# A change to a kernel

A Trainium2 kernel in raw Bass. Each change is traced through the code before it is run; then its result is given, and at the end why.

## The inputs

From the reference program:

~~~python
kernel_name = 'mk_flamingo_gated_d1_seqx_r8_644ce1'
~~~

The reference program's inputs, by name, type and shape:

~~~text
x: float32 [32, 64, 128]
ctx_1024: float32 [32, 64, 128]
itok_BxS2_0_99: int32 [32, 64]
g_xattn: float32 [1]
g_ffn: float32 [1]
L0_xattn_Wq: float32 [128, 128]
L0_xattn_Wk: float32 [128, 128]
L0_xattn_Wv: float32 [128, 128]
L0_xattn_Wo: float32 [128, 128]
L0_xattn_bo: float32 [128]
L0_ffn_router_weight: float32 [16, 128]
L0_ffn_router_bias: float32 [16]
L0_ffn_w_gate: float32 [16, 64, 128]
L0_ffn_w_up: float32 [16, 64, 128]
L0_ffn_w_down: float32 [16, 128, 64]
~~~

## The kernel

This version passes the check below. Parts that the changes do not touch are left out, as marked.

~~~python
from contextlib import ExitStack
import numpy as np
import concourse.bass as bass
from concourse import mybir
F32 = mybir.dt.float32
F32R = mybir.dt.float32r
BF16 = mybir.dt.bfloat16
I32 = mybir.dt.int32
ALU = mybir.AluOpType
ACT = mybir.ActivationFunctionType
AX = mybir.AxisListType
P = 128
B, S, D = 32, 64, 128
H, HD = 16, 8
E, I = 16, 64
NT = B * S // P
HH = H // 2
HP = H // 2
EP = E // 2
GT = 4
NG = NT // GT
NU = NT // 2
UN = 2 * P
ROUTE_STEPS = 39
LOOP_FROM, LOOP_TO = 3, NU - 2
GN = GT * P
NEG = -1000000000.0
NPIECE = 3
X_CHUNKS = [(0, 2), (2, 4), (4, 6), (6, 10), (10, NT)]
TOKEN_CHUNKS = [(0, 2), (2, 6), (6, NT)]
LN_EPS = 1e-5
SM_SCALE = float(1.0 / np.sqrt(HD))
GROUPS, PER_GROUP, TOP_K = 4, 4, 4
LAG = 3
RING = LAG + 1
FILL = 6
ROUTED_SCALE = 2.5
def neg_pieces():
    rest, out = np.float32(NEG), []
    for _ in range(NPIECE):
        piece = (rest.reshape(1).view(np.uint32) & np.uint32(0xFFFF0000)).view(np.float32)[0]
        out.append(piece)
        rest = np.float32(rest - piece)
    assert rest == 0
    return out
# ... lines 46 to 57 left out
    before = np.broadcast_to((j < g).astype(np.float32), (P, GROUPS, GROUPS))
    after = np.broadcast_to((j > g).astype(np.float32), (P, GROUPS, GROUPS))
# ... lines 60 to 62 left out
def build(nc, a, out):
    ctx = ExitStack()
    with ctx:
        def sb(name, shape, dt=F32):
            return ctx.enter_context(nc.sbuf_tensor(name, shape, dt))
        def sem(name):
            return ctx.enter_context(nc.semaphore(name))
        def split(buf, widths):
            ends = np.cumsum(widths).tolist()
            return [buf[:, e - w:e] for e, w in zip(ends, widths)]
        tables = sb("tables", [P, P + HH + 1 + 2 * GROUPS * GROUPS])
# ... lines 74 to 81 left out
        rows = sb("rows", [P, P + E + 2])
        bo_rows, rbias, gates = split(rows, [P, E, 2])
        tgates = sb("tgates", [P, 2])
# ... lines 85 to 97 left out
        x1_all = sb("x1_all", [P, NT, D])
# ... lines 99 to 103 left out
        keys_tok = sb("keys_tok", [P, NT, 2, S], I32)
# ... lines 105 to 155 left out
        comb_parts = sb("comb_parts", [P, GT, 2, E])
        combT = sb("combT", [P, NG * GN], F32R)
        silu_g = sb("silu_g", [P, 2, GN])
        gu = sb("gu", [P, 2, GN])
        hid = sb("hid", [P, 2, GN])
        hid_hi = sb("hid_hi", [P, RING, GN], F32R)
        hid_lo = sb("hid_lo", [P, RING, GN], F32R)
        yT = sb("yT", [P, GN])
        y_out = sb("y_out", [P, NT, D])
        ps = [ctx.enter_context(nc.psum_tensor(f"ps_scores{i}", [P, 2, 512], F32)) for i in range(2)]
        ps_pT = [ctx.enter_context(nc.psum_tensor(f"ps_pT{i}", [P, 4, P], F32)) for i in range(2)]
        ps_front = ctx.enter_context(nc.psum_tensor("ps_front", [P, 512], F32))
        ps_back = ctx.enter_context(nc.psum_tensor("ps_back", [P, 512], F32))
        f_xT, f_kT = ps_front[:, 0:UN], ps_front[:, UN:2 * UN]
        f_v, f_qT = ps_front[:, 0:UN], ps_front[:, UN:2 * UN]
        ps_gate = [ps[0][:, 0, :], ps[0][:, 1, :]]
        ps_up = [ps[1][:, 0, :], ps[1][:, 1, :]]
        ps_comb = [ps_pT[0][:, :, :].rearrange("p a b -> p (a b)"), ps_pT[1][:, :, :].rearrange("p a b -> p (a b)")]
        ps_yT, ps_turned = ps_front, ps_back
        ld_tables, ld_wk, ld_w, ld_mask, ld_mask_rest, ld_rows, ld_back = (
            sem("ld_tables"), sem("ld_wk"), sem("ld_w"), sem("ld_mask"), sem("ld_mask_rest"), sem("ld_rows"), sem("ld_back"))
        ld_moe, ld_wd = sem("ld_moe"), sem("ld_wd")
        ld_x = [sem(f"ld_x{c}") for c in range(len(X_CHUNKS))]
        ld_ctx_k, ld_ctx_v = sem("ld_ctx_k"), sem("ld_ctx_v")
        half_set, q_zeroed, v_set, combT_zeroed = sem("half_set"), sem("q_zeroed"), sem("v_set"), sem("combT_zeroed")
        chain = sem("chain")
        var1_ready, rstd1_ready = sem("var1_ready"), sem("rstd1_ready")
        keep_ready, ones_set, neg_ready, tanh_ready, gbo_ready = (
            sem("keep_ready"), sem("ones_set"), sem("neg_ready"), sem("tanh_ready"), sem("gbo_ready"))
        xh_ready, xk_done, xT_ready, kT_ready, k_exp_ready, first_k_exp = (
            sem("xh_ready"), sem("xk_done"), sem("xT_ready"), sem("kT_ready"), sem("k_exp_ready"), sem("first_k_exp"))
        qv_done, q_ready, v_ready, xbo_ready = sem("qv_done"), sem("q_ready"), sem("v_ready"), sem("xbo_ready")
        scores_done, max_ready, sub_ready, probs_ready = (
            sem("scores_done"), sem("max_ready"), sem("sub_ready"), sem("probs_ready"))
        pT_done, pT_ready = sem("pT_done"), sem("pT_ready")
        pv_done, oT_ready, o_turned, o_inv_ready, o_tok_ready = (
            sem("pv_done"), sem("oT_ready"), sem("o_turned"), sem("o_inv_ready"), sem("o_tok_ready"))
        on_turned, onT_ready, wo_done, x1_ready = sem("on_turned"), sem("onT_ready"), sem("wo_done"), sem("x1_ready")
        st2_ready, mv2_ready, var2_ready, rstd2_ready, xh2_ready = (
            sem("st2_ready"), sem("mv2_ready"), sem("var2_ready"), sem("rstd2_ready"), sem("xh2_ready"))
        x2_turned, x2T_ready, x2hi_ready, x2lo_ready, logits_done, elog_ready = (
            sem("x2_turned"), sem("x2T_ready"), sem("x2hi_ready"), sem("x2lo_ready"), sem("logits_done"), sem("elog_ready"))
        whi_ready, wlo_ready = sem("whi_ready"), sem("wlo_ready")
        parts_ready, parts_turned, combT_ready = sem("parts_ready"), sem("parts_turned"), sem("combT_ready")
        gate_done, up_done, comb_done, silu_ready, gu_ready, hid_ready, down_done = (
            sem("gate_done"), sem("up_done"), sem("comb_done"), sem("silu_ready"), sem("gu_ready"),
            sem("hid_ready"), sem("down_done"))
        hid_hi_ready, hid_lo_ready = sem("hid_hi_ready"), sem("hid_lo_ready")
        yT_ready, y_turned, y_ready, y_sent = sem("yT_ready"), sem("y_turned"), sem("y_ready"), sem("y_sent")
        route_step = sem("route_step")
        x_dram = a["x"].rearrange("b s d -> (b s) d").rearrange("(t p) d -> p t d", p=P)
        out_dram = out.rearrange("b s d -> (b s) d").rearrange("(t p) d -> p t d", p=P)
        ctx_dram = a["ctxT"]
        def v_pair(w, h2):
            return w[:, :].rearrange("p (n h d) -> p n h d", h=2, d=HD)[:, :, h2, :]
        block = ctx.enter_context(nc.Block())
        def pipeline(eng, step):
            for u in range(-1, LOOP_FROM):
                step(u)
            with eng.Fori(LOOP_FROM, LOOP_TO) as u:
                step(u)
            for u in range(LOOP_TO, NU + 3):
                step(u)
        def live(u, d):
            return not isinstance(u, int) or 0 <= u + d < NU
        def step_is(u, k):
            return isinstance(u, int) and u == k
        def past(t, k):
            return not isinstance(t, int) or t >= k
        def unit_tiles(u):
            return bass.ds(2 * u, 2)
        def tile_of(buf, u, j):
            return buf[:, bass.ds(2 * u + j, 1), :].squeeze(1)
        def flat(ap):
            return ap.rearrange("p t d -> p (t d)")
        @block.sync
        def _(sp):
            def load_x(c):
                a_, b_ = X_CHUNKS[c]
                sp.dma_start(x_all[:, a_:b_, :], x_dram[:, a_:b_, :]).then_inc(ld_x[c], 16)
            load_x(0)
            def unit_ctx(u):
                return ctx_dram[:, bass.ds(UN * u, UN)].rearrange("d (t p) -> d t p", t=2)
            def step(u):
                if live(u, 1):
                    if past(u, 0):
                        sp.wait_ge(xk_done, u + 1)
                    sp.dma_start(ctx_k[:, :, :], unit_ctx(u + 1)).then_inc(ld_ctx_k, 16)
                if step_is(u, -1):
                    sp.dma_start(tables[:, :], a["c_tables"]).then_inc(ld_tables, 16)
                    for c in range(1, len(X_CHUNKS)):
                        load_x(c)
                    sp.dma_start(w_back[:, :], a["w_back"]).then_inc(ld_back, 16)
                if live(u, 0):
                    if past(u, 1):
                        sp.wait_ge(qv_done, u + 1)
                    sp.dma_start(ctx_v[:, :, :], unit_ctx(u)).then_inc(ld_ctx_v, 16)
                if step_is(u, 0):
                    sp.dma_start(wg_f[:, :], a["wgT"]).then_inc(ld_moe, 16)
                    sp.dma_start(wu_f[:, :], a["wuT"]).then_inc(ld_moe, 16)
                    sp.dma_start(expert_rows_f[:, :, :], a["c_expert_rows"].rearrange("p (q c) -> p q c", q=EP)
                                 ).then_inc(ld_moe, 16)
                    sp.dma_start(wd_f[:, :, :], a["wdT"].rearrange("(q p) d -> p q d", p=P)).then_inc(ld_wd, 16)
            pipeline(sp, step)
            with sp.Fori(0, NG) as g:
                sp.wait_ge(y_ready, g + 1)
                sp.dma_start(out_dram[:, bass.ds(GT * g, GT), :], y_out[:, bass.ds(GT * g, GT), :]).then_inc(y_sent, 16)
            sp.wait_ge(y_sent, 16 * NG)
        @block.scalar
        def _(act):
            act.dma_start(wk[:, :], a["wk"]).then_inc(ld_wk, 16)
            act.dma_start(w_qv[:, :], a["w_qv"]).then_inc(ld_w, 16)
            keys_flat = keys_tok[:, :, :, :].rearrange("p t b k -> p (t b k)")
            act.dma_start(keys_flat[:, 0:UN], a["itok"][0:1, 0:UN].partition_broadcast(P)).then_inc(ld_mask, 16)
            act.dma_start(keys_flat[:, UN:B * S], a["itok"][0:1, UN:B * S].partition_broadcast(P)).then_inc(ld_mask_rest, 16)
            act.dma_start(rows[:, :], a["rows"].partition_broadcast(P)).then_inc(ld_rows, 16)
            def exp_half(u, j, h):
                n = 4 * u + 2 * j + h + 1
                act.wait_ge(sub_ready, n)
                if past(u, 1):
                    act.wait_ge(pT_done, n - 4)
                nc.scalar.activation(probs[:, j, 512 * h:512 * h + 512],
                                     flat(s_sub[:, j, HH * h:HH * h + HH, :]),
                                     ACT.Exp, scale=SM_SCALE).then_inc(probs_ready, 1)
            def probs_out(u, j, h):
                act.wait_ge(pT_done, 4 * u + 2 * j + h + 1)
                if past(u, 1):
                    act.wait_ge(pv_done, u)
                nc.scalar.copy(pT[:, j, 4 * h:4 * h + 4, :], ps_pT[h][:, :, :]).then_inc(pT_ready, 1)
            def q_out(u, j):
                if past(u, 0):
                    act.wait_ge(scores_done, 4 * u + 2 * j + 2)
                for half in range(2):
                    r = slice(64 * half, 64 * half + 64)
                    nc.scalar.copy(q_blk[r, j, :, 64 * half:64 * half + 64],
                                   f_qT[r, P * j:P * j + P].rearrange("p (b q) -> p b q", b=2)).then_inc(q_ready, 1)
            def step(u):
# ... lines 293 to 312 left out
                if live(u, 1):
                    act.wait_ge(xk_done, u + 2)
                    if past(u, 0):
                        act.wait_ge(qv_done, u + 1)
                    nc.scalar.copy(xT[:, :], f_xT).then_inc(xT_ready, 1)
                    if step_is(u, 0):
                        act.wait_ge(ld_moe, 16 * 3)
                        nc.scalar.copy(wg_hi[:, :], wg_f[:, :]).then_inc(whi_ready, 1)
                        nc.scalar.copy(expert_rows[:, :, :], expert_rows_f[:, :, :]).then_inc(whi_ready, 1)
                if live(u, -1):
                    act.wait_ge(pv_done, u)
                    nc.scalar.copy(flat(oT[:, :, :]), ps_back[:, :]).then_inc(oT_ready, 1)
                if step_is(u, NU):
                    act.wait_ge(combT_zeroed, 1)
                    weights_out(0, ps_front)
                    silu(0, 2)
                if live(u, 1):
# ... lines 330 to 333 left out
                    if step_is(u, 0):
                        nc.scalar.copy(wu_hi[:, :], wu_f[:, :]).then_inc(whi_ready, 1)
                    if step_is(u, 1):
                        act.wait_ge(ld_wd, 16)
                        nc.scalar.copy(wd_hi[:, :, :], wd_f[:, :, :]).then_inc(whi_ready, 1)
                if live(u, -1):
                    act.wait_ge(on_turned, u)
                    nc.scalar.copy(flat(onT[:, :, :]), ps_back[:, 0:UN]).then_inc(onT_ready, 1)
                if step_is(u, NU):
                    hid_high(0, 0)
# ... lines 344 to 359 left out
                if live(u, -2):
                    act.wait_ge(x2_turned, u - 1)
                    if live(u, -3):
                        act.wait_ge(logits_done, u - 2)
                        act.wait_ge(x2lo_ready, u - 2)
                    nc.scalar.copy(x2T[:, :], ps_back[:, 0:UN]).then_inc(x2T_ready, 1)
                    act.wait_ge(x2T_ready, u - 1)
                    nc.scalar.copy(x2_hi[:, bass.ds(UN * (u - 2), UN)], x2T[:, :]).then_inc(x2hi_ready, 1)
                if step_is(u, NU):
                    hid_high(0, 1)
                if step_is(u, NU + 1):
                    hid_high(0, 3)
                if step_is(u, -1):
                    act.wait_ge(ld_rows, 16)
                    nc.scalar.activation(tgates[:, :], gates[:, :], ACT.Tanh).then_inc(tanh_ready, 1)
            def weights_out(g, bank):
                act.wait_ge(parts_turned, g + 1)
                nc.scalar.copy(combT[0:2 * E, bass.ds(GN * g, GN)], bank[0:2 * E, :]).then_inc(combT_ready, 1)
            def silu(g, q):
                n = EP * g + q
                act.wait_ge(gate_done, n + 1)
                if past(n, 2):
                    act.wait_ge(gu_ready, n - 1)
                nc.scalar.activation(silu_g[:, q % 2, :], ps_gate[q % 2], ACT.Silu).then_inc(silu_ready, 1)
            def hid_high(g, q):
                n = EP * g + q
                act.wait_ge(hid_ready, n + 1)
                if past(n, RING):
                    act.wait_ge(down_done, n - RING + 1)
                nc.scalar.copy(hid_hi[:, q % RING, :], hid[:, q % 2, :]).then_inc(hid_hi_ready, 1)
            def yT_out(g):
                act.wait_ge(down_done, EP * (g + 1))
                if past(g, 1):
                    act.wait_ge(y_turned, g)
                nc.scalar.copy(yT[:, :], ps_yT[:, :]).then_inc(yT_ready, 1)
            pipeline(act, step)
            for q in range(FILL, EP - 1):
                silu(0, q)
                hid_high(0, q - 1)
            late_logits = exp_logit[:, NT - GT:NT, :]
            act.wait_ge(elog_ready, NU)
            nc.scalar.activation(late_logits, late_logits, ACT.Exp, scale=-1.0).then_inc(elog_ready, 1)
            silu(0, EP - 1)
            hid_high(0, EP - 2)
            def group(g):
                for q in range(EP):
                    if q == LAG:
                        yT_out(g - 1)
                    silu(g, q)
                    if q == 0:
                        weights_out(g, ps_turned)
                        hid_high(g - 1, EP - 1)
                    else:
                        hid_high(g, q - 1)
            group(1)
            with act.Fori(2, NG) as g:
                group(g)
            hid_high(NG - 1, EP - 1)
            yT_out(NG - 1)
        @block.gpsimd
        def _(pool):
            nc.gpsimd.memset(minus_half[:, :], -0.5).then_inc(half_set, 1)
            nc.gpsimd.memset(ones[:, :], 1.0).then_inc(ones_set, 1)
            nc.gpsimd.memset(v_blk[:, :, :, :], 0.0).then_inc(v_set, 1)
            pool.wait_ge(v_set, 1)
            nc.gpsimd.memset(v_blk[0:64, :, :, 16:17], 1.0).then_inc(v_set, 1)
            nc.gpsimd.memset(v_blk[64:128, :, :, 17:18], 1.0).then_inc(v_set, 1)
            pool.wait_ge(v_set, 3)
            nc.gpsimd.memset(q_blk[:, :, :, :], 0.0).then_inc(q_zeroed, 1)
            pool.wait_ge(half_set, 1)
            def rstd1_of(c):
                pool.wait_ge(var1_ready, c + 1)
                k = slice(*X_CHUNKS[c])
                nc.gpsimd.tensor_tensor(rstd1[:, k], var1[:, k], minus_half[:, k], ALU.pow).then_inc(rstd1_ready, 1)
            def weights_lo(k):
                pool.wait_ge(whi_ready, (1, 3, 4)[k // 2])
                w = slice(512 * (k % 2), 512 * (k % 2) + 512)
                f, hi, lo = ((wg_f[:, w], wg_hi[:, w], wg_lo[:, w]), (wu_f[:, w], wu_hi[:, w], wu_lo[:, w]),
                             (flat(wd_f[:, :, :])[:, w], flat(wd_hi[:, :, :])[:, w], flat(wd_lo[:, :, :])[:, w]))[k // 2]
                nc.gpsimd.tensor_tensor(lo, f, hi.bitcast(F32), ALU.subtract).then_inc(wlo_ready, 1)
            def hid_low(g, q):
                n = EP * g + q
                pool.wait_ge(hid_hi_ready, n + 1)
                if past(n, RING):
                    pool.wait_ge(down_done, n - RING + 1)
                nc.gpsimd.tensor_tensor(hid_lo[:, q % RING, :], hid[:, q % 2, :], hid_hi[:, q % RING, :].bitcast(F32),
                                        ALU.subtract).then_inc(hid_lo_ready, 1)
            def expand(u, j):
                if past(u, 0):
                    pool.wait_ge(scores_done, 4 * u + 2 * j + 2)
                nc.gpsimd.tensor_tensor(k_exp[:, j, :, :, :],
                                        kT[:, j, :, :].unsqueeze(2).broadcast_to([P, 2, HH, S]),
                                        head_mask[:, :].unsqueeze(1).unsqueeze(3).broadcast_to([P, 2, HH, S]),
                                        ALU.mult).then_inc(k_exp_ready, 2 if step_is(u, -1) else 1)
            def step(u):
                if live(u, -2):
                    pool.wait_ge(var2_ready, u - 1)
                    nc.gpsimd.tensor_tensor(rstd2[:, :], var2[:, :], minus_half[:, 0:2], ALU.pow).then_inc(rstd2_ready, 1)
                if step_is(u, 0):
                    rstd1_of(2)
                if step_is(u, 1) or step_is(u, 2):
                    weights_lo(2 * u - 2)
                if step_is(u, NU - 2):
                    weights_lo(4)
                if step_is(u, NU):
                    hid_low(0, 0)
                if step_is(u, NU + 1):
                    hid_low(0, 1)
                    hid_low(0, 2)
                if step_is(u, NU + 2):
                    hid_low(0, 4)
                if live(u, 1):
                    pool.wait_ge(kT_ready, u + 2)
                    if not step_is(u, -1):
                        expand(u, 0)
                if step_is(u, 1) or step_is(u, 2):
                    rstd1_of(u + 2)
                if step_is(u, 0):
                    pool.wait_ge(gbo_ready, 1)
                if live(u, 0):
                    tiles = unit_tiles(u)
                    nc.gpsimd.tensor_tensor(x1_all[:, tiles, :], x_all[:, tiles, :],
                                            gbo[:, :].unsqueeze(1).broadcast_to([P, 2, D]), ALU.add).then_inc(xbo_ready, 1)
                if live(u, 1):
                    expand(u, 1)
                if step_is(u, -1):
                    rstd1_of(1)
                if step_is(u, 1) or step_is(u, 2):
                    weights_lo(2 * u - 1)
                if step_is(u, NU - 2):
                    weights_lo(5)
                if live(u, -2):
                    pool.wait_ge(x2hi_ready, u - 1)
                    cols = bass.ds(UN * (u - 2), UN)
                    nc.gpsimd.tensor_tensor(x2_lo[:, cols], x2T[:, :], x2_hi[:, cols].bitcast(F32),
                                            ALU.subtract).then_inc(x2lo_ready, 1)
                if step_is(u, NU + 1):
                    hid_low(0, 3)
            rstd1_of(0)
            nc.gpsimd.memset(combT[:, :].bitcast(F32), 0.0).then_inc(combT_zeroed, 1)
            pool.wait_ge(ld_tables, 16)
            pipeline(pool, step)
            for q in range(FILL - 1, EP):
                hid_low(0, q)
            with pool.Fori(1, NG) as g:
                for q in range(EP):
                    hid_low(g, q)
        @block.vector
        def _(dve):
            links = [0]
            def link(instruction):
                links[0] += 1
                instruction.then_inc(chain, 1)
                dve.wait_ge(chain, links[0])
            def stats1(c):
                dve.wait_ge(ld_x[c], 16)
                for t in range(*X_CHUNKS[c]):
                    last = nc.vector.bn_stats(stats[:, t, :], x_all[:, t, :])
                link(last)
                for t in range(*X_CHUNKS[c]):
                    last = nc.vector.bn_aggr(mv1[:, t, :], stats[:, t, :])
                link(last)
                k = slice(*X_CHUNKS[c])
                nc.vector.tensor_scalar(var1[:, k], mv1[:, k, 1], LN_EPS, None, ALU.add).then_inc(var1_ready, 1)
            stats1(0)
            def find_kept(c):
                t = slice(*TOKEN_CHUNKS[c])
                nc.vector.tensor_scalar(keep[:, t, :, :], keys_tok[:, t, :, :], 0.0, None, ALU.not_equal
                                        ).then_inc(keep_ready, 1)
            def find_padding(c):
                t = slice(*TOKEN_CHUNKS[c])
                nc.vector.tensor_scalar(neg_rows[:, t, :, :], keys_tok[:, t, :, :], 0.0, neg_col[:, :],
                                        ALU.is_equal, ALU.mult).then_inc(neg_ready, 1)
            def scores_max(u, j, h):
                dve.wait_ge(scores_done, 4 * u + 2 * j + h + 1)
                nc.vector.tensor_reduce(s_max[:, j, HH * h:HH * h + HH],
                                        ps[j][:, h, :].rearrange("p (h k) -> p h k", k=S),
                                        AX.X, ALU.max).then_inc(max_ready, 1)
            def scores_sub(u, j, h):
                n = 4 * u + 2 * j + h + 1
                dve.wait_ge(max_ready, n)
                if past(u, 1):
                    dve.wait_ge(probs_ready, n - 4)
                nc.vector.tensor_tensor(s_sub[:, j, HH * h:HH * h + HH, :],
                                        ps[j][:, h, :].rearrange("p (h k) -> p h k", k=S),
                                        s_max[:, j, HH * h:HH * h + HH].unsqueeze(2).broadcast_to([P, HH, S]),
                                        ALU.subtract).then_inc(sub_ready, 1)
            def route(g):
                n = [0]
                def done(instruction):
                    n[0] += 1
                    instruction.then_inc(route_step, 1)
                def then():
                    dve.wait_ge(route_step, ROUTE_STEPS * g + n[0])
                tiles = bass.ds(GT * g, GT)
                dve.wait_ge(elog_ready, 2 * g + 2 if isinstance(g, int) else NU + 1)
                if past(g, 1):
                    dve.wait_ge(parts_turned, g)
# ... lines 558 to 655 left out
                nc.vector.tensor_tensor(comb_parts[:, :, 1, :], comb[:, :, :], comb_hi[:, :, :].bitcast(F32),
                                        ALU.subtract).then_inc(parts_ready, 1)
                assert n[0] == ROUTE_STEPS, n[0]
            def finish(g):
                dve.wait_ge(y_turned, g + 1)
                tiles = bass.ds(GT * g, GT)
                nc.vector.scalar_tensor_tensor(out=flat(y_out[:, tiles, :]), in0=ps_turned[:, :], scalar=tgates[:, 1:2],
                                               in1=flat(x1_all[:, tiles, :]), op0=ALU.mult, op1=ALU.add
                                               ).then_inc(y_ready, 1)
            def routing(steps, k):
                for _ in range(k):
                    next(steps, None)
            def silu_times_up(g, q):
                n = EP * g + q
                dve.wait_ge(silu_ready, n + 1)
                dve.wait_ge(up_done, n + 1)
                if past(n, 2):
                    dve.wait_ge(hid_ready, n - 1)
                nc.vector.tensor_tensor(gu[:, q % 2, :], silu_g[:, q % 2, :], ps_up[q % 2], ALU.mult).then_inc(gu_ready, 1)
            def weighted(g, q):
                n = EP * g + q
                dve.wait_ge(gu_ready, n + 1)
                dve.wait_ge(comb_done, n + 1)
                if past(n, 2):
                    dve.wait_ge(hid_lo_ready, n - 1)
                nc.vector.tensor_tensor(hid[:, q % 2, :], gu[:, q % 2, :], ps_comb[q % 2], ALU.mult).then_inc(hid_ready, 1)
            def pair(g, q):
                silu_times_up(g, q)
                weighted(g, q)
            route0, route1 = route(0), route(1)
            def step(u):
# ... lines 687 to 706 left out
                if live(u, -2):
                    for j in range(2):
                        last = nc.vector.bn_aggr(mv2[:, j, :], stats2[:, j, :])
                    last.then_inc(mv2_ready, 1)
                    dve.wait_ge(mv2_ready, u - 1)
                    nc.vector.tensor_scalar(var2[:, :], mv2[:, :, 1], LN_EPS, None, ALU.add).then_inc(var2_ready, 1)
                if step_is(u, NU - 2) or step_is(u, NU - 1):
                    routing(route0, 2)
                if step_is(u, NU):
                    routing(route0, ROUTE_STEPS)
                    silu_times_up(0, 0)
                    routing(route1, 5)
                if step_is(u, NU + 1):
                    pair(0, 2)
                    routing(route1, 3)
                if live(u, 0):
                    scores_max(u, 0, 1)
                    scores_sub(u, 0, 1)
                if step_is(u, NU - 2) or step_is(u, NU - 1):
                    routing(route0, 1)
                if step_is(u, 1) or step_is(u, 2):
                    stats1(u + 2)
                if step_is(u, 0):
                    find_padding(2)
                    dve.wait_ge(tanh_ready, 1)
                    nc.vector.tensor_scalar(gbo[:, :], bo_rows[:, :], tgates[:, 0:1], None, ALU.mult).then_inc(gbo_ready, 1)
                if step_is(u, -1):
                    dve.wait_ge(ld_mask, 16)
                    dve.wait_ge(ld_tables, 16)
                    find_kept(0)
                    find_padding(0)
                if live(u, 1):
# ... lines 739 to 743 left out
                    nc.vector.tensor_tensor(kT[:, :, :, :].rearrange("p t b k -> p (t b) k"),
                                            f_kT.rearrange("p (a k) -> p a k", k=S),
                                            keep[:, unit_tiles(u + 1), :, :].rearrange("p t b k -> p (t b) k"),
                                            ALU.mult).then_inc(kT_ready, 1)
                if step_is(u, -1):
                    dve.wait_ge(kT_ready, 1)
                    nc.vector.tensor_tensor(k_exp[:, 0, :, :, :],
                                            kT[:, 0, :, :].unsqueeze(2).broadcast_to([P, 2, HH, S]),
                                            head_mask[:, :].unsqueeze(1).unsqueeze(3).broadcast_to([P, 2, HH, S]),
                                            ALU.mult).then_inc(first_k_exp, 1)
                    stats1(1)
                    dve.wait_ge(ld_mask_rest, 16)
                    find_kept(1)
                    find_padding(1)
                if live(u, -2):
# ... lines 759 to 761 left out
                    for j in range(2):
                        last = nc.vector.tensor_scalar(xh2[:, j, :], tile_of(x1_all, u - 2, j), mv2[:, j, 0:1],
                                                       rstd2[:, j:j + 1], ALU.subtract, ALU.mult)
                    last.then_inc(xh2_ready, 1)
                if live(u, 0):
                    scores_max(u, 1, 0)
                if live(u, -1):
                    dve.wait_ge(o_turned, u)
                    o_ps = ps_back[:, :].rearrange("p (n c) -> p n c", c=32)
                    nc.vector.reciprocal(o_inv[:, :, :], o_ps[:, :, 16:18]).then_inc(o_inv_ready, 1)
                    dve.wait_ge(o_inv_ready, u)
                    nc.vector.tensor_tensor(o_tok[:, :, :, :],
                                            o_ps[:, :, 0:16].rearrange("p n (h d) -> p n h d", h=2),
                                            o_inv[:, :, :].unsqueeze(3).broadcast_to([P, 2 * HP, 2, HD]),
                                            ALU.mult).then_inc(o_tok_ready, 1)
                if step_is(u, NU):
                    silu_times_up(0, 1)
                    weighted(0, 0)
                    weighted(0, 1)
                    routing(route1, 3)
                if step_is(u, NU + 1):
                    pair(0, 3)
                    routing(route1, 3)
                if step_is(u, NU + 2):
                    pair(0, 4)
                    routing(route1, 3)
                if live(u, 0):
                    scores_sub(u, 1, 0)
                if live(u, 0):
                    if live(u, 1):
                        dve.wait_ge(q_ready, 4 * u + 6)
                    else:
                        dve.wait_ge(qv_done, u + 2)
                    if past(u, 1):
                        dve.wait_ge(pv_done, u)
                    else:
                        dve.wait_ge(v_set, 3)
                    for h2 in range(2):
                        r = slice(64 * h2, 64 * h2 + 64)
                        nc.vector.tensor_copy(v_blk[r, :, :, HD * h2:HD * h2 + HD],
                                              f_v[r, :].rearrange("p (b n d) -> p b n d", n=HP, d=HD)).then_inc(v_ready, 1)
                    scores_max(u, 1, 1)
                if live(u, -1):
                    dve.wait_ge(wo_done, u)
                    dve.wait_ge(xbo_ready, u)
                    tiles = flat(x1_all[:, unit_tiles(u - 1), :])
                    nc.vector.scalar_tensor_tensor(out=tiles, in0=ps_back[:, UN:2 * UN], scalar=tgates[:, 0:1],
                                                   in1=tiles, op0=ALU.mult, op1=ALU.add).then_inc(x1_ready, 1)
                    dve.wait_ge(x1_ready, u)
                if live(u, 0):
                    scores_sub(u, 1, 1)
                if step_is(u, NU + 2):
                    pair(0, 5)
                    routing(route1, 3)
                if live(u, -1):
                    for j in range(2):
                        last = nc.vector.bn_stats(stats2[:, j, :], tile_of(x1_all, u - 1, j))
                    last.then_inc(st2_ready, 1)
                if step_is(u, LOOP_FROM - 1):
                    dve.wait_ge(rstd1_ready, len(X_CHUNKS))
                if step_is(u, NU - 2) or step_is(u, NU - 1):
                    routing(route0, 4)
                if step_is(u, NU):
                    routing(route1, 3)
            pipeline(dve, step)
            def group(g, last):
                following = iter(()) if last else route(g + 1)
                for q in range(EP):
                    routing(following, 1)
                    silu_times_up(g, q)
                    routing(following, 1)
                    weighted(g, q)
                    routing(following, 3)
                    if q == LAG:
                        finish(g - 1)
                routing(following, ROUTE_STEPS)
            for q in range(FILL, EP):
                pair(0, q)
                routing(route1, 5)
            routing(route1, ROUTE_STEPS)
            with dve.Fori(1, NG - 1) as g:
                group(g, False)
            group(NG - 1, True)
            finish(NG - 1)
        @block.tensor
        def _(pe):
            def turn(dst, src):
                return nc.tensor.transpose(dst, src, ident[:, :])
            def scores(u, j, h):
                n = 4 * u + 2 * j + h + 1
                pe.wait_ge(q_ready, 4 * u + 2 * j + 2)
                if not step_is(u, 0) or j == 1:
                    pe.wait_ge(k_exp_ready, 2 * u + j + 1)
                if past(u, 1):
                    pe.wait_ge(sub_ready, n - 4)
                else:
                    pe.wait_ge(first_k_exp, 1)
                    pe.wait_ge(ones_set, 1)
# ... lines 860 to 866 left out
            def turn_probs(u, j, h):
                n = 4 * u + 2 * j + h + 1
                pe.wait_ge(probs_ready, n)
                if not isinstance(n, int) or n > 2:
                    pe.wait_ge(pT_ready, n - 2)
                for k in range(4):
                    c = 4 * h + k
                    last = turn(ps_pT[h][:, k, :], probs[:, j, P * c:P * c + P])
                last.then_inc(pT_done, 1)
            def turn_weights(g, bank):
                pe.wait_ge(parts_ready, 2 * g + 2)
                if past(g, 1):
                    pe.wait_ge(combT_ready, g)
                for k in range(GT):
                    last = nc.tensor.transpose(bank[0:2 * E, P * k:P * k + P],
                                               comb_parts[:, k, :, :].rearrange("p a e -> p (a e)"), ident[:, :])
                last.then_inc(parts_turned, 1)
            def product3(dst, w_hi, w_lo, c, tok, done):
                w = slice(P * c, P * c + P)
                nc.tensor.matmul(dst, w_lo[:, w], x2_hi[:, tok], start=True, stop=False)
                nc.tensor.matmul(dst, w_hi[:, w], x2_lo[:, tok], start=False, stop=False)
                nc.tensor.matmul(dst, w_hi[:, w], x2_hi[:, tok], start=False, stop=True).then_inc(done, 1)
            def gate(g, q):
                n = EP * g + q
                tok = bass.ds(GN * g, GN)
                if past(n, 2):
                    pe.wait_ge(silu_ready, n - 1)
                product3(ps_gate[q % 2], wg_hi, wg_lo, q, tok, gate_done)
            def up(g, q):
                n = EP * g + q
                tok = bass.ds(GN * g, GN)
                if past(n, 2):
                    pe.wait_ge(gu_ready, n - 1)
                product3(ps_up[q % 2], wu_hi, wu_lo, q, tok, up_done)
            def gate_up(g, q):
                gate(g, q)
                up(g, q)
            def weights(g, q):
                n = EP * g + q
                pe.wait_ge(combT_ready, g + 1)
                if past(n, 2):
                    pe.wait_ge(hid_ready, n - 1)
                nc.tensor.matmul(ps_comb[q % 2], expert_rows[:, q, :], combT[:, bass.ds(GN * g, GN)], start=True, stop=True
                                 ).then_inc(comb_done, 1)
            def down(g, q):
                n = EP * g + q
                pe.wait_ge(hid_hi_ready, n + 1)
                if q == 0 and past(g, 1):
                    pe.wait_ge(yT_ready, g)
                first, last = q == 0, q == EP - 1
                nc.tensor.matmul(ps_yT[:, :], wd_lo[:, q, :], hid_hi[:, q % RING, :], start=first, stop=False)
                nc.tensor.matmul(ps_yT[:, :], wd_hi[:, q, :], hid_hi[:, q % RING, :], start=False, stop=False)
                pe.wait_ge(hid_lo_ready, n + 1)
                nc.tensor.matmul(ps_yT[:, :], wd_hi[:, q, :], hid_lo[:, q % RING, :], start=False, stop=last
                                 ).then_inc(down_done, 1)
            def turn_y(g):
                pe.wait_ge(yT_ready, g + 1)
                for k in range(GT):
                    last = turn(ps_turned[:, P * k:P * k + P], yT[:, P * k:P * k + P])
                last.then_inc(y_turned, 1)
            def logits(u):
                pe.wait_ge(x2T_ready, u - 2)
                for j in range(2):
                    last = nc.tensor.matmul(ps_back[:, UN + E * j:UN + E * j + E], x2T[:, P * j:P * j + P], rwT[:, :],
                                            start=True, stop=True)
                last.then_inc(logits_done, 1)
            def front(u):
# ... lines 934 to 939 left out
                if step_is(u, -1):
                    pe.wait_ge(ld_tables, 16)
                pe.wait_ge(xh_ready, u + 2)
                for j in range(2):
# ... lines 944 to 961 left out
            def turn_output(u):
                pe.wait_ge(oT_ready, u)
                for k in range(4):
                    last = turn(ps_back[:, P * k:P * k + P], oT[:, k, :])
                last.then_inc(o_turned, 1)
# ... lines 967 to 987 left out
            def turn_normalised(u):
                pe.wait_ge(o_tok_ready, u)
                for j in range(2):
                    last = turn(ps_back[:, P * j:P * j + P],
                                o_tok[:, HP * j:HP * j + HP, :, :].rearrange("p n h d -> p (n h d)"))
                last.then_inc(on_turned, 1)
            def project_output(u):
                pe.wait_ge(onT_ready, u)
                if step_is(u, 1):
                    pe.wait_ge(ld_back, 16)
                for j in range(2):
                    last = nc.tensor.matmul(ps_back[:, UN + P * j:UN + P * j + P], onT[:, j, :], wo[:, :],
                                            start=True, stop=True)
                last.then_inc(wo_done, 1)
            def turn_x2(u):
                pe.wait_ge(xh2_ready, u - 1)
                if live(u, -1):
                    pe.wait_ge(x1_ready, u)
                else:
                    pe.wait_ge(elog_ready, u - 2)
                for j in range(2):
                    last = turn(ps_back[:, P * j:P * j + P], xh2[:, j, :])
                last.then_inc(x2_turned, 1)
# ... lines 1011 to 1051 left out
            def second_drain(u):
                down(0, 0)
                gate_up(0, 4)
                logits(u)
                weights(0, 4)
                down(0, 1)
                turn_x2(u)
            def third_drain(u):
                gate_up(0, 5)
                logits(u)
                weights(0, 5)
                down(0, 2)
            def step(u):
                if isinstance(u, int) and u >= NU - 1:
                    (last_attention, first_drain, second_drain, third_drain)[u - NU + 1](u)
                    return
                if live(u, 0):
                    scores(u, 0, 0)
                if live(u, -1):
                    turn_probs(u - 1, 1, 0)
                if live(u, -3):
                    logits(u)
                if live(u, 0):
                    scores(u, 0, 1)
                if live(u, -1):
                    turn_probs(u - 1, 1, 1)
                front(u)
                if live(u, -1):
                    values(u)
                if live(u, 0):
                    scores(u, 1, 0)
                if live(u, -1):
                    turn_output(u)
                v_and_q(u)
                if live(u, -1):
                    turn_normalised(u)
                if live(u, 0):
                    scores(u, 1, 1)
                if live(u, -1):
                    project_output(u)
                if live(u, 0):
                    turn_probs(u, 0, 0)
                    turn_probs(u, 0, 1)
                if live(u, -2):
                    turn_x2(u)
            pe.wait_ge(ld_wk, 16)
            pipeline(pe, step)
            for q in range(FILL, EP):
                gate_up(0, q)
                weights(0, q)
                down(0, q - LAG)
            pe.wait_ge(elog_ready, NU)
            pe.wait_ge(x2lo_ready, NU)
            with pe.Fori(1, NG) as g:
                for q in range(EP):
                    gate_up(g, q)
                    if q == 0:
                        turn_weights(g, ps_turned)
                    if q == LAG:
                        turn_y(g - 1)
                    down(*((g, q - LAG) if q >= LAG else (g - 1, EP + q - LAG)))
                    weights(g, q)
            for q in range(EP - LAG, EP):
                down(NG - 1, q)
            turn_y(NG - 1)
def kernel(**inputs):
    import concourse.bacc as _bacc
    from concourse.bass_utils import run_bass_kernel_spmd as _run
    f = {k: np.asarray(v) for k, v in inputs.items()}
    arrays = {
        "x": f["x"],
        "ctxT": f["ctx_1024"].reshape(B * S, D).T,
        "itok": f["itok_BxS2_0_99"].reshape(1, B * S),
        "wk": f["L0_xattn_Wk"],
        "w_qv": np.concatenate([f["L0_xattn_Wq"], f["L0_xattn_Wv"]], 1),
        "w_back": np.concatenate([f["L0_xattn_Wo"], f["L0_ffn_router_weight"].T], 1),
        "rows": np.concatenate([f["L0_xattn_bo"], f["L0_ffn_router_bias"], f["g_xattn"], f["g_ffn"]]),
        "wgT": f["L0_ffn_w_gate"].reshape(E * I, D).T,
        "wuT": f["L0_ffn_w_up"].reshape(E * I, D).T,
        "wdT": f["L0_ffn_w_down"].transpose(0, 2, 1).reshape(E * I, D),
    }
    arrays.update(constants())
    arrays = {k: np.ascontiguousarray(v) for k, v in arrays.items()}
    nc = _bacc.Bacc("TRN2", target_bir_lowering=False, num_devices=1)
    aps = {k: nc.dram_tensor(f"in_{k}", v.shape, mybir.dt.from_np(v.dtype), kind="ExternalInput").ap()
           for k, v in arrays.items()}
    out = nc.dram_tensor("out_x", (B, S, D), F32, kind="ExternalOutput").ap()
    build(nc, aps, out)
    r = _run(nc, [{f"in_{k}": v for k, v in arrays.items()}], core_ids=[0])
    return r.results[0]["out_x"]
~~~

## The check

Each version is built for the chip and then run in the instruction-level simulator with its race detector on. The run must end, and the outputs must be finite and agree with the reference within bounds. A version can fail by a data race, a semaphore race, a deadlock, NaN or inf, wrong values, a read of memory that it has not written, or a refusal by the build. The simulator fills memory that was never written with NaN and refuses most reads of bytes that still belong to an earlier tile.

## Change 1, to the kernel above

~~~diff
--- before.py
+++ after.py
@@ -200,7 +200,7 @@
         gate_done, up_done, comb_done, silu_ready, gu_ready, hid_ready, down_done = (
             sem("gate_done"), sem("up_done"), sem("comb_done"), sem("silu_ready"), sem("gu_ready"),
             sem("hid_ready"), sem("down_done"))
-        hid_hi_ready, hid_lo_ready = sem("hid_hi_ready"), sem("hid_lo_ready")
+        hid_hi_ready, hid_lo_ready, last_lo_ready = sem("hid_hi_ready"), sem("hid_lo_ready"), sem("last_lo_ready")
         yT_ready, y_turned, y_ready, y_sent = sem("yT_ready"), sem("y_turned"), sem("y_ready"), sem("y_sent")
         route_step = sem("route_step")
         x_dram = a["x"].rearrange("b s d -> (b s) d").rearrange("(t p) d -> p t d", p=P)
@@ -228,12 +228,14 @@
             return buf[:, bass.ds(2 * u + j, 1), :].squeeze(1)
         def flat(ap):
             return ap.rearrange("p t d -> p (t d)")
+        keys_flat = keys_tok[:, :, :, :].rearrange("p t b k -> p (t b k)")
         @block.sync
         def _(sp):
             def load_x(c):
                 a_, b_ = X_CHUNKS[c]
                 sp.dma_start(x_all[:, a_:b_, :], x_dram[:, a_:b_, :]).then_inc(ld_x[c], 16)
             load_x(0)
+            sp.dma_start(tables[:, :], a["c_tables"]).then_inc(ld_tables, 16)
             def unit_ctx(u):
                 return ctx_dram[:, bass.ds(UN * u, UN)].rearrange("d (t p) -> d t p", t=2)
             def step(u):
@@ -242,7 +244,9 @@
                         sp.wait_ge(xk_done, u + 1)
                     sp.dma_start(ctx_k[:, :, :], unit_ctx(u + 1)).then_inc(ld_ctx_k, 16)
                 if step_is(u, -1):
-                    sp.dma_start(tables[:, :], a["c_tables"]).then_inc(ld_tables, 16)
+                    sp.dma_start(rows[:, :], a["rows"].partition_broadcast(P)).then_inc(ld_rows, 16)
+                    sp.dma_start(keys_flat[:, UN:B * S], a["itok"][0:1, UN:B * S].partition_broadcast(P)
+                                 ).then_inc(ld_mask_rest, 16)
                     for c in range(1, len(X_CHUNKS)):
                         load_x(c)
                     sp.dma_start(w_back[:, :], a["w_back"]).then_inc(ld_back, 16)
@@ -257,18 +261,19 @@
                                  ).then_inc(ld_moe, 16)
                     sp.dma_start(wd_f[:, :, :], a["wdT"].rearrange("(q p) d -> p q d", p=P)).then_inc(ld_wd, 16)
             pipeline(sp, step)
-            with sp.Fori(0, NG) as g:
+            with sp.Fori(0, NG - 1) as g:
                 sp.wait_ge(y_ready, g + 1)
                 sp.dma_start(out_dram[:, bass.ds(GT * g, GT), :], y_out[:, bass.ds(GT * g, GT), :]).then_inc(y_sent, 16)
-            sp.wait_ge(y_sent, 16 * NG)
+            for h in range(2):
+                sp.wait_ge(y_ready, NG + h)
+                t = slice(NT - GT + 2 * h, NT - GT + 2 * h + 2)
+                sp.dma_start(out_dram[:, t, :], y_out[:, t, :]).then_inc(y_sent, 16)
+            sp.wait_ge(y_sent, 16 * (NG + 1))
         @block.scalar
         def _(act):
             act.dma_start(wk[:, :], a["wk"]).then_inc(ld_wk, 16)
+            act.dma_start(keys_flat[:, 0:UN], a["itok"][0:1, 0:UN].partition_broadcast(P)).then_inc(ld_mask, 16)
             act.dma_start(w_qv[:, :], a["w_qv"]).then_inc(ld_w, 16)
-            keys_flat = keys_tok[:, :, :, :].rearrange("p t b k -> p (t b k)")
-            act.dma_start(keys_flat[:, 0:UN], a["itok"][0:1, 0:UN].partition_broadcast(P)).then_inc(ld_mask, 16)
-            act.dma_start(keys_flat[:, UN:B * S], a["itok"][0:1, UN:B * S].partition_broadcast(P)).then_inc(ld_mask_rest, 16)
-            act.dma_start(rows[:, :], a["rows"].partition_broadcast(P)).then_inc(ld_rows, 16)
             def exp_half(u, j, h):
                 n = 4 * u + 2 * j + h + 1
                 act.wait_ge(sub_ready, n)
@@ -393,12 +398,11 @@
                     act.wait_ge(y_turned, g)
                 nc.scalar.copy(yT[:, :], ps_yT[:, :]).then_inc(yT_ready, 1)
             pipeline(act, step)
-            for q in range(FILL, EP - 1):
-                silu(0, q)
-                hid_high(0, q - 1)
+            silu(0, FILL)
             late_logits = exp_logit[:, NT - GT:NT, :]
             act.wait_ge(elog_ready, NU)
             nc.scalar.activation(late_logits, late_logits, ACT.Exp, scale=-1.0).then_inc(elog_ready, 1)
+            hid_high(0, FILL - 1)
             silu(0, EP - 1)
             hid_high(0, EP - 2)
             def group(g):
@@ -415,7 +419,11 @@
             with act.Fori(2, NG) as g:
                 group(g)
             hid_high(NG - 1, EP - 1)
-            yT_out(NG - 1)
+            act.wait_ge(down_done, EP * NG)
+            act.wait_ge(y_turned, NG - 1)
+            for h in range(2):
+                c = slice(UN * h, UN * h + UN)
+                nc.scalar.copy(yT[:, c], ps_yT[:, c]).then_inc(yT_ready, 1)
         @block.gpsimd
         def _(pool):
             nc.gpsimd.memset(minus_half[:, :], -0.5).then_inc(half_set, 1)
@@ -501,9 +509,11 @@
             pipeline(pool, step)
             for q in range(FILL - 1, EP):
                 hid_low(0, q)
-            with pool.Fori(1, NG) as g:
+            with pool.Fori(1, NG - 1) as g:
                 for q in range(EP):
                     hid_low(g, q)
+            for q in range(EP - 1):
+                hid_low(NG - 1, q)
         @block.vector
         def _(dve):
             links = [0]
@@ -718,7 +728,7 @@
                     routing(route1, 5)
                 if step_is(u, NU + 1):
                     pair(0, 2)
-                    routing(route1, 3)
+                    routing(route1, 4)
                 if live(u, 0):
                     scores_max(u, 0, 1)
                     scores_sub(u, 0, 1)
@@ -778,13 +788,12 @@
                     silu_times_up(0, 1)
                     weighted(0, 0)
                     weighted(0, 1)
-                    routing(route1, 3)
                 if step_is(u, NU + 1):
                     pair(0, 3)
-                    routing(route1, 3)
+                    routing(route1, 4)
                 if step_is(u, NU + 2):
                     pair(0, 4)
-                    routing(route1, 3)
+                    routing(route1, 4)
                 if live(u, 0):
                     scores_sub(u, 1, 0)
                 if live(u, 0):
@@ -812,7 +821,7 @@
                     scores_sub(u, 1, 1)
                 if step_is(u, NU + 2):
                     pair(0, 5)
-                    routing(route1, 3)
+                    routing(route1, 4)
                 if live(u, -1):
                     for j in range(2):
                         last = nc.vector.bn_stats(stats2[:, j, :], tile_of(x1_all, u - 1, j))
@@ -822,7 +831,7 @@
                 if step_is(u, NU - 2) or step_is(u, NU - 1):
                     routing(route0, 4)
                 if step_is(u, NU):
-                    routing(route1, 3)
+                    routing(route1, 4)
             pipeline(dve, step)
             def group(g, last):
                 following = iter(()) if last else route(g + 1)
@@ -837,12 +846,22 @@
                 routing(following, ROUTE_STEPS)
             for q in range(FILL, EP):
                 pair(0, q)
-                routing(route1, 5)
+                routing(route1, 6)
             routing(route1, ROUTE_STEPS)
             with dve.Fori(1, NG - 1) as g:
                 group(g, False)
             group(NG - 1, True)
-            finish(NG - 1)
+            dve.wait_ge(hid_hi_ready, EP * NG)
+            dve.wait_ge(down_done, EP * NG - RING)
+            q = EP - 1
+            nc.vector.tensor_tensor(hid_lo[:, q % RING, :], hid[:, q % 2, :], hid_hi[:, q % RING, :].bitcast(F32),
+                                    ALU.subtract).then_inc(last_lo_ready, 1)
+            for h in range(2):
+                dve.wait_ge(y_turned, NG + h)
+                t = slice(NT - GT + 2 * h, NT - GT + 2 * h + 2)
+                nc.vector.scalar_tensor_tensor(out=flat(y_out[:, t, :]), in0=ps_turned[:, UN * h:UN * h + UN],
+                                               scalar=tgates[:, 1:2], in1=flat(x1_all[:, t, :]),
+                                               op0=ALU.mult, op1=ALU.add).then_inc(y_ready, 1)
         @block.tensor
         def _(pe):
             def turn(dst, src):
@@ -916,7 +935,10 @@
                 first, last = q == 0, q == EP - 1
                 nc.tensor.matmul(ps_yT[:, :], wd_lo[:, q, :], hid_hi[:, q % RING, :], start=first, stop=False)
                 nc.tensor.matmul(ps_yT[:, :], wd_hi[:, q, :], hid_hi[:, q % RING, :], start=False, stop=False)
-                pe.wait_ge(hid_lo_ready, n + 1)
+                if isinstance(n, int) and n == EP * NG - 1:
+                    pe.wait_ge(last_lo_ready, 1)
+                else:
+                    pe.wait_ge(hid_lo_ready, n + 1)
                 nc.tensor.matmul(ps_yT[:, :], wd_hi[:, q, :], hid_lo[:, q % RING, :], start=False, stop=last
                                  ).then_inc(down_done, 1)
             def turn_y(g):
@@ -1113,7 +1135,11 @@
                     weights(g, q)
             for q in range(EP - LAG, EP):
                 down(NG - 1, q)
-            turn_y(NG - 1)
+            for h in range(2):
+                pe.wait_ge(yT_ready, NG + h)
+                for k in (2 * h, 2 * h + 1):
+                    last = turn(ps_turned[:, P * k:P * k + P], yT[:, P * k:P * k + P])
+                last.then_inc(y_turned, 1)
 def kernel(**inputs):
     import concourse.bacc as _bacc
     from concourse.bass_utils import run_bass_kernel_spmd as _run
~~~

### Trace

1. Hunks in order.
 - Semaphores: `last_lo_ready` is added.
 - `keys_flat` moves to the outer scope.
 - SP issues `tables` right after `load_x(0)`; in step -1 it now loads `rows` and the rest of `keys_flat`.
 - SP's output loop covers NG-1 groups, then two half-group stores; the final `y_sent` target is 16*(NG+1).
 - ACT keeps three of its loads, reordered.
 - ACT's late exp moves ahead of `hid_high(0, FILL - 1)`.
 - ACT's last `yT_out` becomes two half copies of `ps_yT` into `yT`, each raising `yT_ready`.
 - Pool drops `hid_low(NG-1, EP-1)`.
 - DVE's `routing(route1, ...)` counts change.
 - DVE takes over the last `hid_lo` subtract and splits the last `finish` in two.
 - PE's `down` waits on `last_lo_ready` for the last n; the last `turn_y` becomes two halves on `ps_turned`.

2. Constants: NT = 32*64/128 = 16, NG = 4, NU = 8, EP = 8, UN = 256, GN = 512, RING = 4.

3. Loads. Does any moved load lose its wait or its count? `ld_tables`, `ld_rows`, `ld_mask` and `ld_mask_rest` each still receive one DMA of 16. Their printed waits are for 16: `act.wait_ge(ld_rows, 16)`, `dve.wait_ge(ld_mask_rest, 16)`, `pe.wait_ge(ld_tables, 16)`. The destinations are the same and nothing waits ahead of these issues on SP in step -1, since `past(u, 0)` is false there. `keys_flat` is defined before both blocks that use it. This closes.

4. ACT order at the drain. Could the exp before `hid_high(0, 5)` make a cycle? The old loop ran q = 6 only, so the new list has the same items. ACT does `silu(0,6)`, which needs `gate_done` 7. PE issues `gate_up(0,6)` after `third_drain`; its waits are `silu_ready` 5 and `gu_ready` 5, both met by earlier work. The exp needs `elog_ready` 8, which follows the logits of `third_drain`; the instruction that raises it is in a left-out part. PE's logits do not need `hid_high(0,5)`: the last `down` in that drain is `down(0, 2)`. DVE's `pair(0,6)` needs `hid_lo_ready` 5, so only `hid_high(0,4)`, which precedes this point at the drain as far as the printed counts show. No cycle is visible here.

5. Routing counts. Each `routing` call only advances a generator on DVE. The first advance of `route1` remains at `routing(route1, 5)` in step NU, so its entry waits (`elog_ready` 4, `parts_turned` 1) keep their place. The final `routing(route1, ROUTE_STEPS)` still drains it. The body of `route` is partly left out, but the DVE order inside one route is unchanged. The interleaving creates no new wait in the printed lines.

6. Last `hid_lo`. n = 8*4-1 = 31. DVE waits `hid_hi_ready` 32, which follows ACT's read of `hid[:, 1, :]` and so DVE's own write of it. Slot 31 % 4 = 3 was last used by n = 27, whose `down` raises `down_done` to 28; the wait is EP*NG-RING = 28. So the old reader is done, and with it Pool's old write. PE's `down(3, 7)` has integer n = 31 and takes `pe.wait_ge(last_lo_ready, 1)`. The other downs wait for at most 31 on `hid_lo_ready`, and Pool delivers 8*3 + 7 = 31. DVE may use SBUF operands in this subtract, and all start at partition 0. No fault here.

7. Half counts. `yT_ready`: `yT_out(0..2)` give 3; the halves give 4 and 5; PE waits NG+h = 4, 5. `y_turned`: PE's loop gives 3, the halves 4 and 5; DVE waits 4, 5. `y_ready`: `finish(0..2)` give 3, then 4 and 5; SP waits 4, 5. `y_sent`: three loop stores and two halves, 5*16 = 80 = 16*(NG+1). The token slices are 12:14 and 14:16, with columns 0:256 and 256:512. Counts and shapes agree.

8. ACT halves against PE. ACT's second half reads `ps_yT`, which is `ps_front`, while PE writes `ps_turned`, which is `ps_back`. `ps_front` is fully written, because `act.wait_ge(down_done, EP * NG)` waits 32. These are different banks, and `yT` halves are disjoint columns. Clean.

9. PE's second half against DVE's first half. Is there an order between them? `ps_back` is `[P, 512]` F32, 2048 bytes per partition, exactly one bank. PE:
 `pe.wait_ge(yT_ready, NG + h)`, then `turn(ps_turned[:, P * k:P * k + P], ...)`.
For h = 0 it writes columns 0:256 and raises `y_turned` to 4. For h = 1 it waits only for `yT_ready` 5, an ACT increment, then writes columns 256:512. DVE, on `y_turned` 4, reads `in0=ps_turned[:, 0:256]` in the same bank on all 128 partitions. Its end raises `y_ready` to 4, which only SP awaits.
So no wait holds PE's h = 1 transposes behind DVE's h = 0 read. Does ACT carry an order across? ACT's second copy follows its first with no wait on DVE, so no.
The bytes are disjoint, but the Trainium skill's PSUM page says a TensorE write and a VectorE access in one bank and quadrant at the same time raise `PSUM_COLLISION`, disjoint columns included, and that the hardware does not arbitrate.

10. Timing. ACT starts its second half as soon as the first is through, while PE turns the first half and DVE begins. The second copy's end and the DVE read thus fall close together, and PE's transposes can land inside the read.

11. Do other lines rely on bank order? `turn_x2` writes columns 0:256 and waits on `x1_ready`, whose DVE read is of `ps_back[:, UN:2 * UN]`. The v copy from `f_v` waits on `q_ready`, ACT's read of the other half of `ps_front`. Those waits serialise disjoint halves of one bank; step 9 has no such wait. Before the change, one `turn_y` covered the whole bank before `finish` read it.

12. Earlier use of `ps_back`: DVE's `finish(2)` read precedes DVE's work for q = 4 to 7 of group 3, which feeds `down_done` 32 and so the first half's `yT_ready`. The first half is ordered; only the second is exposed.

13. Ranking. Loads, counts, the ring slot and the drain order hold. The one fault is the split tail: PE writes the second half of `ps_turned` while DVE may read the first half of the same bank, with no path of waits between them. The values would probably still be right in the simulator, so the expected failure is the race detector reporting a PSUM bank conflict.

Verdict before the run: it fails with a data race (chance of passing: 8 in 100).

### Result

The version failed with a data race.

~~~text
PsumBankConflict: PSUM bank conflict (core 0): DVE READ(ps_back) and the earlier PE WRITE(ps_back) both use PSUM bank 7, partitions 0-31, and nothing orders them: the earlier instruction is PE instruction #992 and engine DVE is only synchronized with PE instructions through #990.
Prior Instruction I-2992 :  PE Matmult out=[dt.float32@ps_back_set+384:[[512, 128], [1, 128]]] in=[dt.float32@tables_set:[[169, 128], [1, 128]], dt.float32@yT_set+384:[[512, 128], [1, 128]]] start_tensor_calc=True stop_tensor_calc=True is_transpose=True tile_size=(128, 128) tile_position=(0, 0)  update:S[y_turned]++1
Current Instruction I-1876 : DVE TensorScalarPtr wait:S[y_turned]>=4 out=[dt.float32@y_out_set+1536:[[2048, 128], [1, 256]]] in=[dt.float32@ps_back_set:[[512, 128], [1, 256]], dt.float32@tgates_set+1:[[2, 128], [1, 1]], dt.float32@x1_all_set+1536:[[2048, 128], [1, 256]]] op0=AluOpType.mult reverse0=False op1=AluOpType.add reverse1=False apply_transpose=False is_tensor_scalar_addr=False is_scalar_tensor_tensor=True is_tensor_tensor_scan=False negate_second_output=False  update:S[y_ready]++1
~~~

## Trying a fix

Step 9 found it: `ps_back_set+384` is the k = 3 transpose, PE #992, of half h = 1, while DVE's read waits only for `y_turned` 4, covering PE through #990. A separate bank keeps the halves overlapped; `ps_gate[0]` is idle by then.

~~~diff
--- before.py
+++ after.py
@@ -173,4 +173,5 @@
         ps_comb = [ps_pT[0][:, :, :].rearrange("p a b -> p (a b)"), ps_pT[1][:, :, :].rearrange("p a b -> p (a b)")]
         ps_yT, ps_turned = ps_front, ps_back
+        ps_halves = [ps_back, ps_gate[0]]
         ld_tables, ld_wk, ld_w, ld_mask, ld_mask_rest, ld_rows, ld_back = (
             sem("ld_tables"), sem("ld_wk"), sem("ld_w"), sem("ld_mask"), sem("ld_mask_rest"), sem("ld_rows"), sem("ld_back"))
@@ -860,5 +861,5 @@
                 dve.wait_ge(y_turned, NG + h)
                 t = slice(NT - GT + 2 * h, NT - GT + 2 * h + 2)
-                nc.vector.scalar_tensor_tensor(out=flat(y_out[:, t, :]), in0=ps_turned[:, UN * h:UN * h + UN],
+                nc.vector.scalar_tensor_tensor(out=flat(y_out[:, t, :]), in0=ps_halves[h][:, UN * h:UN * h + UN],
                                                scalar=tgates[:, 1:2], in1=flat(x1_all[:, t, :]),
                                                op0=ALU.mult, op1=ALU.add).then_inc(y_ready, 1)
@@ -1139,5 +1140,5 @@
                 pe.wait_ge(yT_ready, NG + h)
                 for k in (2 * h, 2 * h + 1):
-                    last = turn(ps_turned[:, P * k:P * k + P], yT[:, P * k:P * k + P])
+                    last = turn(ps_halves[h][:, P * k:P * k + P], yT[:, P * k:P * k + P])
                 last.then_inc(y_turned, 1)
 def kernel(**inputs):
~~~

PE's second half now writes the bank of `ps_gate[0]`, so DVE's first read shares no bank with it. That bank's last reader is ACT's `silu(3, 6)`, which precedes ACT's raise of `yT_ready` to 5, and PE waits for that. No semaphore count or PSUM total changes. What remains is a second fault hidden behind the first in the last few instructions; the traced counts there agree, so that risk is small. Chance of passing: 93 in 100.

The patched version passed the check.

The run confirms the forecast: with the second half in `ps_gate[0]` no conflict and no hidden second fault shows; the patched version was not run on a chip. The patch cures the fault. It adds no wait and gives up no part of the change: PE may still turn the second half while DVE reads the first. No other printed place needs mending. The other hunks passed together with it, not one by one.

## Why change 1 failed

The deciding rule is that two engines may not use one PSUM bank and quadrant at once, and that disjoint columns do not separate them; it is in the message and the Trainium skill's PSUM page. By that page, accesses that overlap raise `PSUM_COLLISION` and can corrupt the read, so a chip is exposed too; not run there. In the passing kernel a single `turn_y` filled the whole bank before `finish` read it.

The trace in hindsight. The forecast was right. Step 9 decided it: it found that `yT_ready` 5 carries no order from DVE's first read, and that the columns share one bank. The message confirms that pair of accesses. Recounted and holding: `down_done` 28 for the ring slot, 31 Pool increments of `hid_lo_ready`, `y_sent` 80. The patched version keeps the load moves, the early issue of `tables` included, the drain order, the routing counts, the DVE subtract and the half counts, which settles those doubts in the simulator. Step 4 rested partly on left-out drain code, step 5 on the left-out body of `route`. Step 10's overlap in time and step 13's remark on right values were estimates, not run. Step 11 is too wide on the v copy: its wait for `q_ready` at `4 * u + 6` covers only the first tile's `q_out` copies of the next unit, the order of the second tile's copies is not shown by that wait, and the last unit waits on `qv_done` instead.

To carry over. When a PSUM evacuation is split into halves for overlap, check that the second half's PE write and the other engine's read of the first half are ordered, one way or the other, or share no bank and quadrant; disjoint columns of one bank do not separate them.
